# A change to a kernel

A Trainium2 kernel in raw Bass. Each change is traced through the code before it is run; then its result is given, and at the end why.

## The inputs

The reference program's inputs, by name, type and shape:

~~~text
L0_attn_x: float32 [8, 2048, 512]
L0_attn_log_A: float32 [512, 64]
L0_attn_B_param: float32 [512, 64]
L0_attn_C: float32 [512, 64]
L0_attn_D: float32 [512]
L0_ffn_ln_g: float32 [512]
L0_ffn_ln_b: float32 [512]
L0_ffn_w_qkv_l: float32 [512, 1536]
L0_ffn_w_out_l: float32 [512, 512]
L0_ffn_null_q: float32 [512]
L0_ffn_rt_q: float32 [1, 512]
L0_ffn_rt_kv: float32 [1, 512]
L0_ffn_rms_g: float32 [512]
L0_ffn_w_q_h: float32 [512, 512]
L0_ffn_w_kv_h: float32 [512, 8, 128]
L0_ffn_null_kv: float32 [2, 8, 64]
L0_ffn_w_out_h: float32 [512, 512]
~~~

## The kernel

This version passes the check below. Parts that the changes do not touch are left out, as marked.

~~~python
from contextlib import ExitStack
import numpy as np
import concourse.bass as bass
import concourse.mybir as mybir
F32 = mybir.dt.float32
I32 = mybir.dt.int32
U32 = mybir.dt.uint32
BF16 = mybir.dt.bfloat16
F32R = mybir.dt.float32r
ALU = mybir.AluOpType
ACT = mybir.ActivationFunctionType
AX_X = mybir.AxisListType.X
P = 128
BATCH, SEQ, DIM, STATE = 8, 2048, 512, 64
HEADS, DH = 8, 64
HDH = HEADS * DH
QKV = 3 * HDH
WIN = 64
PAIRS = HEADS // 2
CHUNK = P
NCH = SEQ // CHUNK
TILES = BATCH * NCH
KC = DIM // P
DT = 0.1
EPS = 1e-5
N_ITERS = 50
# ... lines 27 to 29 left out
SUB = 16
# ... lines 31 to 35 left out
    def sb(name, shape, dt=dtype):
        return ctx.enter_context(nc.sbuf_tensor(name, shape, dt))
    def ps(name, shape, dt=dtype):
        return ctx.enter_context(nc.psum_tensor(name, shape, dt))
    def sem(name):
        return ctx.enter_context(nc.semaphore(name))
# ... lines 42 to 44 left out
def wait(eng, sem, value):
    if not isinstance(value, int) or value > 0:
        eng.wait_ge(sem, value)
# ... lines 48 to 53 left out
def load_group_part(sp, x, to, done, g, chunks):
    x_v = x.rearrange("b (c p) d -> c p b d", p=P)
    for c in chunks:
        sp.dma_start(to[:, c], x_v[c, :, :, g * P:(g + 1) * P]).then_inc(done, 16)
def prepare_phase(nc, x, log_A, B_param, C, D, keep, kpad, first_group, first_in, new_sem, spent):
# ... lines 59 to 61 left out
    with ExitStack() as ctx:
        sb, ps, _ = open_tensors(nc, ctx)
        def sem(name):
            spent["prepare"].append(new_sem(name))
            return spent["prepare"][-1]
        xin = [sb(f"xin{i}", [P, tiles_per_load, DIM]) for i in range(4)]
# ... lines 68 to 102 left out
        with nc.Block() as block:
            @block.sync
            def _(sp):
                for n, a in enumerate((log_A, B_param, C)):
                    rows = a.rearrange("(h p two) n -> p h (two n)", p=P, two=2)
                    sp.dma_start(raw[:, n], rows).then_inc(par_in, 16)
# ... lines 109 to 172 left out
            def _(v):
# ... lines 174 to 178 left out
                nc.vector.tensor_scalar(abar[:, :], abar[:, :], -1.0, 1.0, ALU.mult, ALU.add).then_inc(dve, 1)
# ... lines 180 to 191 left out
                with v.Fori(0, loads // 4) as t4:
                    for i in range(4):
                        v.wait_ge(x_in[i], t4 * 16 + 16)
                        for n in range(tiles_per_load):
                            nc.vector.bn_stats(bn[:, bass.ds(t4 * 16 + i * tiles_per_load + n, 1), :],
                                               xin[i][:, n, :]).then_inc(stats_done, 1)
# ... lines 198 to 200 left out
                v.wait_ge(stats_done, TILES)
# ... lines 202 to 205 left out
                nc.vector.tensor_tensor(krow[:, :, CHUNK - 1:CHUNK], krow[:, :, CHUNK - 1:CHUNK],
                                        spread(dcol[:, :], [1, KC], [1, 1]), ALU.add).then_inc(krow_made, 1)
FINISH_STEPS = 11
def finish_stats(nc, v, chain, n, bn, mean, rstd, tmp, tmp2, sqrt_done):
# ... lines 210 to 223 left out
    nc.vector.tensor_scalar(tmp[:, :], tmp[:, :], EPS, None, ALU.add).then_inc(sqrt_done, 1)
# ... lines 225 to 230 left out
def conv_phase(nc, x, keep, kpad, x2, first_group, first_in, new_sem, spent):
    COLS = NCH * BATCH
    x2_v = x2.rearrange("b (c p) d -> c p b d", p=P)
    groups = DIM // P
    BANKS = (0, 2, 1, 3)
    with ExitStack() as ctx:
        sb, ps, _ = open_tensors(nc, ctx)
        def sem(name):
            spent["convolution"].append(new_sem(name))
            return spent["convolution"][-1]
        xg = [first_group, sb("xg1", [P, NCH, BATCH, P])]
        xn = [sb(f"xn{i}", [P, SUB, COLS]) for i in range(2)]
# ... lines 243 to 272 left out
        with nc.Block() as block:
# ... lines 274 to 299 left out
            def _(v):
                HALF = SUB // 2
                def normalise(g, sub, it, par, h):
                    src = xg[g % 2][:, :, :, columns(sub * SUB + h * HALF, HALF)].rearrange("p c b d -> p b c d")
                    dst = xn[par][:, h * HALF:(h + 1) * HALF, :]
                    nc.vector.tensor_tensor(dst.rearrange("p d (b c) -> p b c d", c=NCH), src, spread(mean[:, :], [NCH, BATCH], [1, NCH], [0, HALF]),
                                            ALU.subtract).then_inc(norm_step, 1)
                    v.wait_ge(norm_step, it * 2 + h + 1)
                    nc.vector.tensor_tensor(dst, dst, by_column(rstd), ALU.mult).then_inc(normed, 1)
                def add_y(g, sub, f):
                    at = xg[g % 2][:, :, :, columns(sub * SUB, SUB)].rearrange(
                        "p c b (q two) -> p two b c q", two=2)[:, f // 2, :, :, f % 2 * 4:f % 2 * 4 + 4]
                    nc.vector.tensor_tensor(at, ps_y[f][:, :, :].rearrange("p q (b c) -> p b c q", c=NCH), at,
                                            ALU.add).then_inc(y_added, 1)
                def scan(it, par):
# ... lines 315 to 317 left out
                    nc.vector.tensor_tensor_scan(state[par][:, :, :, :].rearrange("p q b c -> p (q b c)"),
                                                 decay_wide[:, :, :, :].rearrange("p q b c -> p (q b c)"),
                                                 ps_state[:, :, :].rearrange("p q n -> p (q n)"),
                                                 0.0, ALU.mult, ALU.add).then_inc(scanned, 1)
# ... lines 322 to 349 left out
            def _(act):
# ... lines 351 to 355 left out
                def keep_tails(it):
                    wait(act, states_summed, it * 2)
                    for h in range(2):
                        act.wait_ge(tails_turned, it * 2 + h + 1)
                        nc.scalar.activation(tail[:, 4 * h:4 * h + 4, :], ps_tail[:, 4 * h:4 * h + 4, :],
                                             ACT.Identity).then_inc(tails_made, 1)
# ... lines 362 to 366 left out
                def turn_toep(it):
                    act.wait_ge(toep_in, it * 16 + 16)
                    nc.scalar.activation(toep[it % 2][:, :, :], toep_back[:, :, ::-1], ACT.Identity).then_inc(toep_made, 1)
# ... lines 370 to 403 left out
            def _(pe):
# ... lines 405 to 425 left out
                def make_y(it, par):
                    pe.wait_ge(toep_made, it + 1)
                    pe.wait_ge(scanned, it + 1)
                    for h in range(2):
                        pair = BANKS[2 * h:2 * h + 2]
# ... lines 431 to 436 left out
                        for i in range(4):
                            for f in pair:
                                q, mine = f % 2 * 4 + i, slice(f // 2 * STATE, (f // 2 + 1) * STATE)
# ... lines 440 to 452 left out
def light_weights_phase(nc, ln_g, ln_b, w_qkv, w_out, null_q, rt_q, rt_kv, w, spent):
    with ExitStack() as ctx:
        sb, ps, sem = open_tensors(nc, ctx)
# ... lines 456 to 471 left out
        with nc.Block() as block:
# ... lines 473 to 477 left out
            def _(sp):
# ... lines 479 to 484 left out
                for row, src in ((null_row[:, :], null_q), (w["rt"][:, 0], rt_q[0]), (w["rt"][:, 1], rt_kv[0])):
                    sp.dma_start(row, bass.AP(tensor=src.tensor, offset=src.offset,
                                              ap=[[0, P], [1, DIM]])).then_inc(rest_in, 16)
# ... lines 488 to 503 left out
            def _(v):
                v.wait_ge(cols_in, 16 * 2)
                nc.vector.tensor_scalar(g_q[:, :], g_col[:, :], DH ** -0.5, None, ALU.mult).then_inc(dve, 1)
# ... lines 507 to 521 left out
                nc.vector.tensor_tensor(w["out_lo"][:, :, :], raw_o[:, :, :], w["out_hi"][:, :, :].bitcast(F32),
                                        ALU.subtract).then_inc(dve, 1)
                v.wait_ge(made, ROW)
                nc.vector.tensor_tensor(w["row"][:, :], ps_row[:, :], null_row[:, :], ALU.add).then_inc(dve, 1)
                v.wait_ge(dve, ROW_KEPT)
            @block.scalar
            def _(act):
# ... lines 529 to 537 left out
                nc.scalar.activation(w["out_hi"][:, :, :], raw_o[:, :, :], ACT.Identity).then_inc(hi_made, 1)
RING = 8
AHEAD = 8
GT = 4
# ... lines 542 to 547 left out
def light_phase(nc, x2, out, w, keep, s_all):
    x2_t = x2.rearrange("b (c p) d -> (b c) p d", p=P)
    out_t = out.rearrange("b (c p) d -> (b c) p d", p=P)
    with ExitStack() as ctx:
        sb, ps, sem = open_tensors(nc, ctx)
        xin = sb("l_xin", [P, AHEAD, DIM])
        xres = sb("l_xres", [P, 2, DIM])
        bn = sb("l_bn", [P, 2, GT, 6])
        dev = sb("l_dev", [P, GT])
        var = sb("l_var", [P, GT])
# ... lines 558 to 565 stand in the diff
        xt_lo = sb("l_xt_lo", [P, KC, RING * P], F32R)
# ... lines 567 to 578 stand in the diff
        ps_s = ps("l_ps_s", [P, 2, PAIRS, 2 * P])
        ps_a = ps("l_ps_a", [P, 512])
        ps_b = ps("l_ps_b", [P, 512])
        ps_c = ps("l_ps_c", [P, 512])
        ps_d = ps("l_ps_d", [P, 512])
# ... lines 584 to 598 stand in the diff
        def windows_of(j):
            if j == 0:
                return ((LO, MAIN), (HI, BOTH))
            if j == NCH - 1:
                return ((LO, BOTH), (HI, MAIN))
            return ((slice(0, P), BOTH),)
        def key_runs(j, win):
            at, end = j % RING * P, RING * P
            if win == 0:
                if j == 0:
                    return [(WIN, at, P)]
                if at == 0:
                    return [(0, end - WIN, WIN), (WIN, 0, P)]
                return [(0, at - WIN, WIN + P)]
# ... lines 613 to 615 left out
        def units(j):
            r = (j + 1) % GT
            if r == 0:
                return (("q", 3, (j - 7) // GT), ("k", 0, (j - 3) // GT), ("k", 1, (j - 3) // GT))
            g = (j - 3 - r) // GT
            if r == 1:
                return (("k", 2, g), ("k", 3, g), ("v", 0, g))
            if r == 2:
                return (("v", 1, g), ("v", 2, g), ("v", 3, g))
            return (("q", 0, g), ("q", 1, g), ("q", 2, g))
        def done(n):
            return min(n, TILES) if isinstance(n, int) else n
        def steps(eng, body):
            for g in range(NCH):
                body(g, g, lambda k, g=g: g - k >= 0)
# ... lines 631 to 637 stand in the diff
            def _(sp):
# ... lines 639 to 649 stand in the diff
                steps(sp, body)
                for i in range(2):
                    sp.wait_ge(res_out[i], 16 * TILES // 2)
            @block.tensor
# ... lines 654 to 664 stand in the diff
                    kind, n, group = what
                    tokens = slice(group % 2 * GROUP, (group % 2 + 1) * GROUP)
                    for k in range(KC):
                        if kind == "v":
                            mine = slice(tokens.start + n * P, tokens.start + (n + 1) * P)
                            left = xt_hi[:, k, mine], xt_lo[:, k, mine]
                            right = w["qkv_hi"][:, k, 2 * HDH:QKV], w["qkv_lo"][:, k, 2 * HDH:QKV]
                        else:
                            at = (HDH if kind == "k" else 0) + n * P
                            left = w["qkv_hi"][:, k, at:at + P], w["qkv_lo"][:, k, at:at + P]
                            right = xt_hi[:, k, tokens], xt_lo[:, k, tokens]
# ... lines 676 to 682 stand in the diff
                    wait(pe, u1_kept, done(g - 3 if (j + 1) % GT == 0 else g - 4))
                    wait(pe, u2_kept, done(g - 3))
                    wait(pe, u3_kept, done(g - 3))
                def scores(j):
                    t = (j - 7) % NCH
                    for pair in range(PAIRS):
                        for h, win in ((0, 0), (1, 1), (0, 1), (1, 0)):
                            rows = slice(h * DH, (h + 1) * DH)
                            for col, key, n in key_runs(t, win):
                                last = nc.tensor.matmul(
                                    ps_s[win * WIN:(win + 1) * WIN, h, pair, col:col + n],
                                    q_t[rows, pair, t % GT * P + win * WIN:t % GT * P + (win + 1) * WIN],
                                    k_t[rows, pair, key:key + n], start=True, stop=True)
                    last.then_inc(s_made, 1)
                def turn_main(bank, j, h, made):
                    for pair in range(PAIRS):
                        last = nc.tensor.transpose(bank[:, pair * P:(pair + 1) * P], prob[j % 2][:, h, pair, MAIN],
                                                   ident[:, :])
                    last.then_inc(made, 1)
                def turn_side(j):
                    for n in range(HEADS):
                        side, cols = prob[j % 2][:, n // PAIRS, n % PAIRS, SIDE], slice(n * WIN, (n + 1) * WIN)
                        if j != NCH - 1:
                            last = nc.tensor.matmul(ps_c[LO, cols], side, ident[:, HI], start=True, stop=True)
# ... lines 707 to 773 stand in the diff
                kind, n, group = what
                if kind == "v":
                    return val[:, (group * GT + n) % RING, :]
                if kind == "k":
                    return k_t[:, n, group % 2 * GROUP:(group % 2 + 1) * GROUP]
                return q_t[:, n, :]
            @block.scalar
            def _(act):
# ... lines 782 to 796 stand in the diff
                def keep_unit(bank, what, kept):
                    if what[0] == "v":
                        nc.scalar.activation(unit_target(what), bank[:, :], ACT.Identity).then_inc(kept, 1)
                    else:
                        nc.scalar.activation(unit_target(what), bank[:, :], ACT.Identity,
                                             bias=w["bias_" + what[0]][:, what[1]:what[1] + 1]).then_inc(kept, 1)
# ... lines 803 to 809 stand in the diff
                    for rows, cols in windows_of(t):
                        for pair in range(PAIRS):
                            last = nc.scalar.activation(
                                prob[t % 2][rows, h, pair, cols], ps_s[rows, h, pair, cols], ACT.Exp,
                                bias=neg_max[rows, t % 2, h, pair:pair + 1],
# ... lines 815 to 837 stand in the diff
                        roots((g - j) + GT * ((j + 4) // GT + 1))
                steps(act, body)
            @block.vector
            def _(v):
# ... lines 842 to 852 stand in the diff
                        nc.vector.tensor_copy(unit_target(what), bank[:, :]).then_inc(kept, 1)
                    else:
                        nc.vector.tensor_scalar(unit_target(what), bank[:, :], w["bias_" + what[0]][:, what[1]:what[1] + 1],
                                                None, ALU.add).then_inc(kept, 1)
                def tile_stats(t, j, passes):
                    wait(v, x_in[j % AHEAD], passes)
                    nc.vector.bn_stats(bn[:, j // GT % 2, j % GT, :], xin[:, j % AHEAD, :]).then_inc(bn_made, 1)
                def stat_chain(at):
                    done = 0
                    def step(ins):
                        nonlocal done
                        done += 1
                        ins.then_inc(stat_step, 1)
                        v.wait_ge(stat_step, at + done)
# ... lines 867 to 884 left out
                def divisors(first, j, at, roots_done):
# ... lines 886 to 890 left out
                    step(nc.vector.tensor_scalar(newton[:, :, :], newton[:, :, :], -0.5, 1.5, ALU.mult, ALU.add))
# ... lines 892 to 894 left out
                    nc.vector.scalar_tensor_tensor(out=keep["rms_scale"][:, one], in0=root[:, 2, :],
                                                   scalar=float(np.float32(DIM ** 0.5)), in1=root[:, 0, :],
                                                   op0=ALU.mult, op1=ALU.mult)
                    step(nc.vector.scalar_tensor_tensor(out=keep["shift2"][:, one], in0=keep["mean2"][:, one], scalar=-1.0,
                                                        in1=root[:, 0, :], op0=ALU.mult, op1=ALU.mult))
                    nc.vector.tensor_tensor(keep["shift23"][:, one], keep["shift2"][:, one], root[:, 1, :],
                                            ALU.mult).then_inc(stats_made, GT)
                STAT_STEPS = 16
                def chain_at(g, j, tiles):
                    return (g - j) * (STAT_STEPS // GT) + (j + tiles) // GT * STAT_STEPS
                def routing_dots(g, j):
# ... lines 906 to 912 stand in the diff
                        at = slice(first, first + NCH) if isinstance(g, int) else bass.ds(first, NCH)
                        wait(v, dot_step, 2 * g + 2)
                        nc.vector.tensor_copy(s_all[:, :, at], dots[:, :, :])
                for t in range(7):
                    tile_stats(t, t, 16)
                squares(0, 0, 0)
# ... lines 919 to 935 stand in the diff
                        for h in range(2):
                            for rows, cols in windows_of(t):
                                last = nc.vector.tensor_reduce(neg_max[rows, t % 2, h, :], ps_s[rows, h, :, cols], AX_X, ALU.max,
                                                               negate=True)
                            last.then_inc(max_made, 1)
# ... lines 941 to 967 stand in the diff
                    if live(-7):
                        tile_stats(g + 7, (j + 7) % NCH, (g - j) * 2 + 16 * ((j + 7) // AHEAD + 1))
                        if j % GT == 0:
                            squares(g + 4, (j + 4) % NCH, chain_at(g, j, 4))
                steps(v, body)
            @block.gpsimd
# ... lines 974 to 984 stand in the diff
                        for h in range(2):
                            mine = prob[t % 2][:, h, :, :]
                            nc.gpsimd.tensor_tensor(mine, mine, spread(inv[:, t % 2, h, :], [1, PAIRS], [0, WIN + P]),
                                                    ALU.mult).then_inc(p_normed, 1)
                steps(pool, body)
ROUTES = 2
ROWS = ROUTES * BATCH
QB, KVB = NQ // P, NKV // P
BIG_BIT = 30
def heavy_weights(nc, ctx, rms_g, w_q, w_kv, null_kv, w_out, null_q, w):
    sb, _, sem = open_tensors(nc, ctx)
    raw_q = sb("hw_raw_q", [P, KC, HDH])
    raw_kv = sb("hw_raw_kv", [P, KC, HEADS, 2, DH])
    raw_parts = sb("hw_raw_parts", [P, 2, KC, HDH])
# ... lines 999 to 1003 left out
    def on_sync(sp):
# ... lines 1005 to 1013 left out
        for row, src in ((w["null_v"][:, :], null_kv[1]), (w["null_row"][:, :], null_q)):
            sp.dma_start(row, bass.AP(tensor=src.tensor, offset=src.offset,
                                      ap=[[0, P], [1, DIM]])).then_inc(loaded, 16)
    def on_gpsimd(pool):
# ... lines 1018 to 1027 left out
        for hi, lo, raw in ((w["q_hi"], w["q_lo"], raw_q[:, :, :]), (w["k_hi"], w["k_lo"], raw_parts[:, 0]),
                            (w["v_hi"], w["v_lo"], raw_parts[:, 1])):
            nc.gpsimd.tensor_tensor(lo[:, :, :], raw, hi[:, :, :].bitcast(F32), ALU.subtract).then_inc(lo_made, 1)
        pool.wait_ge(lo_made, 3)
        nc.gpsimd.tensor_tensor(w["null_k"][DH:P, :, 0], raw_null[DH:P, :], null_hi[DH:P, :].bitcast(F32),
                                ALU.subtract).then_inc(lo_made, 1)
        pool.wait_ge(lo_made, 4)
    def on_scalar(act):
        act.wait_ge(loaded, 16 * LOADS)
        nc.scalar.activation(w["null_k"][0:DH, :, 0], raw_null[0:DH, :], ACT.Identity).then_inc(hi_made, 1)
        nc.scalar.activation(null_hi[DH:P, :], raw_null[DH:P, :], ACT.Identity).then_inc(hi_made, 1)
        act.wait_ge(scaled, 3 * KC + 1)
        nc.scalar.activation(w["q_hi"][:, :, :], raw_q[:, :, :], ACT.Identity).then_inc(hi_made, 1)
        nc.scalar.activation(w["k_hi"][:, :, :], raw_parts[:, 0], ACT.Identity).then_inc(hi_made, 1)
        nc.scalar.activation(w["v_hi"][:, :, :], raw_parts[:, 1], ACT.Identity).then_inc(hi_made, 1)
    return on_sync, on_gpsimd, on_scalar
def routing_phase(nc, s_all, keep, lists, weights):
    COLS = ROWS * NCH
    HI = max(QB, KVB)
    PARTS = 2 + 3 * 3
    with ExitStack() as ctx:
        sb, ps, sem = open_tensors(nc, ctx)
        blocks = sb("r_blocks", [P, P])
        ones = sb("r_ones", [P, P])
        before = sb("r_before", [P, P])
# ... lines 1053 to 1064 left out
        cut = sb("r_cut", [P, ROUTES], U32)
# ... lines 1066 to 1113 left out
        with nc.Block() as block:
# ... lines 1115 to 1187 left out
            def _(act):
# ... lines 1189 to 1204 left out
                def lists_of_two(r2):
                    for par in range(2):
                        row = r2 * 2 + par
                        wait(act, list_made, r2 * 2)
                        nc.scalar.activation(row_what[par][:, :, :, :],
                                             what[:, columns(row * NCH, NCH), :, :], ACT.Identity).then_inc(what_moved, 1)
                    for par in range(2):
                        row = r2 * 2 + par
                        act.wait_ge(list_made, row + 1)
                        nc.scalar.activation(listed[:, columns(row, 1), :, :].rearrange("p o w h -> p (o w h)"),
                                             ps_list[par][:, 0:PARTS * HI], ACT.Identity).then_inc(list_kept, 1)
                each(act, ROWS // 2, lists_of_two)
            @block.vector
            def _(v):
                done = 0
                def step(ins, at=None):
# ... lines 1221 to 1223 left out
                    v.wait_ge(dve, done if at is None else at + done)
                def start_step(r, at=None):
                    step(nc.vector.tensor_tensor(top[:, r:r + 1], s_max[:, r:r + 1], neg_a[:, r:r + 1], ALU.min), at)
                    nc.vector.tensor_scalar(gap[:, r, :], s_t[:, r, :], neg_a[:, r:r + 1], top[:, r:r + 1],
                                            ALU.min, ALU.subtract).then_inc(gap_made[r], 1)
# ... lines 1229 to 1232 left out
                def try_bit(r, at=None):
                    step(nc.vector.tensor_scalar(bit[:, r:r + 1], bit[:, r:r + 1], 1, None, ALU.logical_shift_right), at)
                    step(nc.vector.tensor_tensor(cand[:, r:r + 1], cut[:, r:r + 1], bit[:, r:r + 1], ALU.bitwise_or), at)
                    nc.vector.tensor_scalar(over[:, r, :], score[:, r, :], cand[:, r:r + 1].bitcast(F32), 0.0,
                                            ALU.is_ge, ALU.add, accum_out=sums[:, r:r + 1]).then_inc(counted[r], 1)
# ... lines 1238 to 1258 left out
                with v.Fori(0, N_ITERS - 2) as i:
                    at = i * ITER_STEPS + before_loop
                    done = 0
# ... lines 1262 to 1265 left out
                done = before_loop + done * (N_ITERS - 2)
                for r in range(ROUTES):
                    end_step(r, N_ITERS - 1)
                    nc.vector.tensor_scalar(gap[:, r, :], s_t[:, r, :], neg_a[:, r:r + 1], 0.0,
                                            ALU.subtract, ALU.min).then_inc(gap_made[r], 1)
# ... lines 1271 to 1276 left out
                with v.Fori(0, BIG_BIT - 1) as i:
                    at = i * BIT_STEPS + before_loop
                    done = 0
# ... lines 1280 to 1283 left out
                done = before_loop + done * (BIG_BIT - 1)
# ... lines 1285 to 1367 left out
def heavy_phase(nc, x2, out, w, keep, lists, shared):
# ... lines 1369 to 1373 left out
    KT = NKV // P
# ... lines 1375 to 1378 left out
    with ExitStack() as ctx:
        sb, ps, sem = open_tensors(nc, ctx)
# ... lines 1381 to 1387 left out
        xt_lo = [sb("h_xt_lo0", rows_shape, F32R), nc.alloc_sbuf_tensor_at("h_xt_lo1", rows_shape, F32R, offset=at_probs_t)]
# ... lines 1389 to 1391 left out
        val = sb("h_val", [P, KT, HDH])
# ... lines 1393 to 1402 left out
        res = [sb("h_res", [P, DIM]), shared]
# ... lines 1404 to 1408 left out
        res_out = [sem(f"h_res_out{i}") for i in range(2)]
        doubled = [sem(f"h_doubled{a}") for a in range(PAIRS)]
# ... lines 1411 to 1432 left out
        with nc.Block() as block:
            @block.sync
            def _(sp):
                with sp.Fori(0, BATCH) as b:
                    for a in range(PAIRS):
                        sp.wait_ge(lo_kept, b * ROWT + a + 1)
                        for odd in range(2):
                            mine, other = slice(odd * DH, odd * DH + DH), slice(DH - odd * DH, P - odd * DH)
                            for q2 in (q2_hi, q2_lo):
                                sp.dma_start(q2[other, 2 * a + odd, :].bitcast(F32),
                                             q2[mine, 2 * a + odd, :].bitcast(F32)).then_inc(doubled[a], 16)
            def scatter(pool, t):
                pool.wait_ge(res_made, t + 1)
                nc.gpsimd.indirect_dma_start(
                    out=out_rows, out_offset=bass.IndirectOffsetOnAxis(ap=entry("token", t // QB, t % QB), axis=0),
                    in_=res[t % 2][:, :], in_offset=None, compute_op=ALU.add).then_inc(res_out[t % 2], 16)
            @block.gpsimd
            def _(pool):
# ... lines 1451 to 1459 left out
                for b in range(BATCH):
                    for n in range(b * ROWT + SLOTS, min((b + 1) * ROWT + SLOTS, BATCH * ROWT)):
                        gather(n)
                    for qt in range(QB):
# ... lines 1464 to 1471 left out
                        nc.gpsimd.tensor_copy(inv_wide[:, :].rearrange("p (h d) -> p h d", h=HEADS),
                                              spread(inv[:, qt % 2, :], [1, HEADS], [0, DH])).then_inc(inv_wide_made, 1)
# ... lines 1474 to 1476 left out
                for i in range(2):
                    pool.wait_ge(res_out[i], 16 * BATCH * QB // 2)
            @block.tensor
            def _(pe):
# ... lines 1481 to 1519 left out
                def scores(b, i):
# ... lines 1521 to 1525 left out
                    for half in range(2):
                        cols, rows = slice(half * 512, half * 512 + 512), slice(qt * P, (qt + 1) * P)
# ... lines 1528 to 1540 left out
                def attend(b, pair, half):
                    qt, k = pair // PAIRS, pair % PAIRS
                    pe.wait_ge((pt_kept_dve, pt_kept_act)[half], b * STEPS + 2 * pair + 2)
                    if k == 0 and half == 0:
                        wait(pe, o_read, b * QB + qt)
                    for n in range(half * HALF, (half + 1) * HALF):
                        for odd in range(2):
                            h = 2 * k + odd
                            last = nc.tensor.matmul(ps_o[odd * DH:(odd + 1) * DH, k * P:(k + 1) * P],
                                                    val[:, n, h * DH:(h + 1) * DH], probs_t[(2 * pair + odd) % 4][:, n, :],
                                                    start=(n == 0), stop=(n == KT - 1))
                    last.then_inc(attended, 1)
# ... lines 1553 to 1620 left out
            def _(act):
# ... lines 1622 to 1633 left out
                def keep_hi(b, m, dst, cols, n):
                    act.wait_ge(projected, b * 20 + m + 1)
                    for odd in range(2):
                        mine = slice(odd * DH, odd * DH + DH)
# ... lines 1638 to 1688 left out
            def _(v):
# ... lines 1690 to 1699 left out
                def keep_lo(b, m, n):
                    v.wait_ge(hi_kept, b * ROWT + n + 1)
                    for odd in range(2):
                        mine, other = slice(odd * DH, odd * DH + DH), slice(DH - odd * DH, P - odd * DH)
# ... lines 1704 to 1800 left out
def ssm_then_routed_attention(nc, x, log_A, B_param, C, D, ln_g, ln_b, w_qkv, w_out, null_q, rt_q, rt_kv,
                              rms_g, w_q_h, w_kv_h, null_kv, w_out_h, out):
    kpad = nc.dram_tensor("taps_padded", (DIM, KPAD), F32, kind="Internal").ap()
    x2 = nc.dram_tensor("x2", (BATCH, SEQ, DIM), F32, kind="Internal").ap()
    with ExitStack() as whole:
        sb, _, _ = open_tensors(nc, whole)
# ... lines 1807 to 1816 left out
        sb, _, _ = open_tensors(nc, whole)
# ... lines 1818 to 1825 left out
            w = {"rt": sb("w_rt", [P, ROUTES, DIM]), "row": sb("w_row", [P, DIM])}
# ... lines 1827 to 1831 left out
        sb, _, _ = open_tensors(nc, whole)
# ... lines 1833 to 1855 left out
~~~

## The check

Each version is built for the chip and then run in the instruction-level simulator with its race detector on. The run must end, and the outputs must be finite and agree with the reference within bounds. A version can fail by a data race, a semaphore race, a deadlock, NaN or inf, wrong values, a read of memory that it has not written, or a refusal by the build. The simulator fills memory that was never written with NaN and refuses most reads of bytes that still belong to an earlier tile.

## Change 1, to the kernel above

~~~diff
--- before.py
+++ after.py
@@ -558,8 +558,8 @@
         square = sb("l_square", [P, 3, GT])
         root = sb("l_root", [P, 3, GT])
         newton = sb("l_newton", [P, 3, GT])
-        x2n = sb("l_x2n", [P, 2, DIM])
-        xn = sb("l_xn", [P, 2, DIM])
+        x2n = sb("l_x2n", [P, DIM])
+        xn = sb("l_xn", [P, DIM])
         dot_out = sb("l_dot_out", [P, DIM])
         dots = sb("l_dots", [P, 2, NCH])
         xt_hi = sb("l_xt_hi", [P, KC, RING * P], F32R)
@@ -567,12 +567,13 @@
         q_t = sb("l_q_t", [P, PAIRS, GROUP])
         k_t = sb("l_k_t", [P, PAIRS, RING * P])
         val = sb("l_val", [P, RING, HDH])
+        val_side = sb("l_val_side", [P, 2, HDH])
         prob = [sb(f"l_prob{i}", [P, 2, PAIRS, WIN + P]) for i in range(2)]
         neg_max = sb("l_neg_max", [P, 2, 2, PAIRS])
         total = sb("l_total", [P, 2, 2, PAIRS])
         inv = sb("l_inv", [P, 2, 2, PAIRS])
         pt_main = sb("l_pt_main", [P, 2, PAIRS, P])
-        pt_side = sb("l_pt_side", [P, 2, PAIRS, WIN])
+        pt_side = sb("l_pt_side", [P, 2, PAIRS, P])
         at_hi = sb("l_at_hi", [P, KC, P], F32R)
         at_lo = sb("l_at_lo", [P, KC, P], F32R)
         res = sb("l_res", [P, 2, DIM])
@@ -584,15 +585,16 @@
         x_in = [sem(f"l_x_in{i}") for i in range(AHEAD)]
         xres_in = [sem(f"l_xres_in{i}") for i in range(2)]
         res_out = [sem(f"l_res_out{i}") for i in range(2)]
+        side_in = [sem(f"l_side_in{i}") for i in range(2)]
         (bn_made, stat_step, square_made, root_made, stats_made, zeroed, x_normed, xt_made, xt_hi_kept, xt_kept,
          u1_made, u2_made, u3_made, u1_kept, u2_kept, u3_kept, s_made, max_made, exp_made, inv_made, dot_step,
-         p_normed, x_plus, main0_made, main1_made, side_made, before_made, main0_kept, main1_kept, side_kept, o_made, o_hi_kept, o_kept,
+         p_normed, x_plus, main0_made, main1_made, side_made, main0_kept, main1_kept, side_kept, o_made, o_hi_kept, o_kept,
          out_made, res_made) = (sem("l_" + n) for n in (
              "bn_made stat_step square_made root_made stats_made zeroed x_normed xt_made xt_hi_kept xt_kept "
              "u1_made u2_made u3_made u1_kept u2_kept u3_kept s_made max_made exp_made inv_made dot_step "
-             "p_normed x_plus main0_made main1_made side_made before_made main0_kept main1_kept side_kept o_made o_hi_kept o_kept "
+             "p_normed x_plus main0_made main1_made side_made main0_kept main1_kept side_kept o_made o_hi_kept o_kept "
              "out_made res_made").split())
-        ZEROED = 3
+        ZEROED = 5
         ident = keep["ident"]
         LO, HI = slice(0, WIN), slice(WIN, P)
         SIDE, MAIN, BOTH = slice(0, WIN), slice(WIN, WIN + P), slice(0, WIN + P)
@@ -631,7 +633,7 @@
             with eng.Fori(1, BATCH - 1) as b:
                 for j in range(NCH):
                     body(b * NCH + j, j, lambda k: True)
-            for g in range(TILES - NCH, TILES + 10):
+            for g in range(TILES - NCH, TILES + 11):
                 body(g, g % NCH, lambda k, g=g: 0 <= g - k < TILES)
         with nc.Block() as block:
             @block.sync
@@ -639,11 +641,18 @@
                 for t in range(AHEAD):
                     sp.dma_start(xin[:, t, :], x2_t[t]).then_inc(x_in[t], 16)
                 def body(g, j, live):
-                    if live(9):
-                        wait(sp, res_made, g - 8)
-                        sp.dma_start(out_t[g - 9], res[:, (j - 9) % 2, :]).then_inc(res_out[(j - 9) % 2], 16)
-                    if live(7):
-                        sp.dma_start(xres[:, (j - 7) % 2, :], x2_t[g - 7]).then_inc(xres_in[(j - 7) % 2], 16)
+                    if live(10):
+                        wait(sp, res_made, g - 9)
+                        sp.dma_start(out_t[g - 10], res[:, j % 2, :]).then_inc(res_out[j % 2], 16)
+                    if live(8):
+                        at = (j - 8) % NCH
+                        sp.dma_start(xres[:, j % 2, :], x2_t[g - 8]).then_inc(xres_in[j % 2], 16)
+                        if not live(10):
+                            wait(sp, u1_kept, g - 5)
+                            wait(sp, u2_kept, g - 4)
+                            wait(sp, u3_kept, g - 4)
+                        for keys, tile in ((LO, at if at == NCH - 1 else at + 1), (HI, at if at == 0 else at - 1)):
+                            sp.dma_start(val_side[keys, j % 2, :], val[keys, tile % RING, :]).then_inc(side_in[j % 2], 16)
                     if live(-AHEAD):
                         wait(sp, x_normed, g + 1)
                         sp.dma_start(xin[:, j % AHEAD, :], x2_t[g + AHEAD]).then_inc(x_in[j % AHEAD], 16)
@@ -654,11 +663,10 @@
             def _(pe):
                 def transpose_x(g, j):
                     wait(pe, x_normed, g + 1)
-                    wait(pe, u2_kept, done(g - 3))
-                    if isinstance(g, int) and g < 4:
+                    if isinstance(g, int) and g < 12:
                         wait(pe, xt_kept, g)
                     for k in range(KC):
-                        last = nc.tensor.transpose(ps_a[:, k * P:(k + 1) * P], xn[:, j % 2, k * P:(k + 1) * P],
+                        last = nc.tensor.transpose(ps_c[:, k * P:(k + 1) * P], xn[:, k * P:(k + 1) * P],
                                                    ident[:, :])
                     last.then_inc(xt_made, 1)
                 def unit(bank, what, made):
@@ -676,7 +684,8 @@
                         last = product(nc, bank[:, :], left, right, k == 0, k == KC - 1)
                     last.then_inc(made, 1)
                 def first_unit(g, j):
-                    wait(pe, u3_kept, done(g - 3))
+                    if isinstance(g, int) and g < 12:
+                        wait(pe, u1_kept, g - 4)
                     unit(ps_b, units(j)[0], u1_made)
                 def scores_ready(g, j):
                     wait(pe, exp_made, 2 * (g - 7))
@@ -707,67 +716,62 @@
                         if j != 0:
                             last = nc.tensor.matmul(ps_c[HI, cols], side, ident[:, LO], start=True, stop=True)
                     last.then_inc(side_made, 1)
-                def attend(g, j):
-                    def main(n, last):
-                        h, pair = n % 2, n // 2
-                        return nc.tensor.matmul(ps_d[h * DH:(h + 1) * DH, pair * P:(pair + 1) * P],
-                                                val[:, j % RING, n * DH:(n + 1) * DH], pt_main[:, h, pair, :],
-                                                start=(pair == 0), stop=last and pair == PAIRS - 1, skip_group_check=True)
-                    def beside(n, keys, tile, at, last):
-                        h, pair = n % 2, n // 2
-                        return nc.tensor.matmul(ps_d[h * DH:(h + 1) * DH, pair * P + at:pair * P + at + WIN],
-                                                val[keys, tile % RING, n * DH:(n + 1) * DH], pt_side[keys, h, pair, :],
-                                                start=False, stop=last and pair == PAIRS - 1, skip_group_check=True)
-                    last_tile = j == NCH - 1
-                    for n in range(4):
-                        done_before = main(n, False)
-                    if j != 0:
+                def attend(j):
+                    for keys, probs in ((val[:, j % RING], pt_main), (val_side[:, j % 2], pt_side)):
                         for n in range(HEADS):
-                            done_before = beside(n, HI, j - 1, 0, False)
-                    done_before.then_inc(before_made, 1)
-                    wait(pe, before_made, g - 7)
-                    for n in range(4, HEADS):
-                        last = main(n, last_tile)
-                    if not last_tile:
-                        for n in range(HEADS):
-                            last = beside(n, LO, j + 1, WIN, True)
+                            h, pair = n % 2, n // 2
+                            last = nc.tensor.matmul(ps_d[h * DH:(h + 1) * DH, pair * P:(pair + 1) * P],
+                                                    keys[:, n * DH:(n + 1) * DH], probs[:, h, pair, :],
+                                                    start=(probs is pt_main and pair == 0),
+                                                    stop=(probs is pt_side and pair == PAIRS - 1), skip_group_check=True)
                     last.then_inc(o_made, 1)
                 pe.wait_ge(zeroed, ZEROED)
                 transpose_x(0, 0)
                 def body(g, j, live):
                     if live(4):
+                        wait(pe, main0_kept, g - 8)
                         first_unit(g, j)
-                    if live(7):
-                        scores_ready(g, j)
-                    if live(9):
-                        wait(pe, o_kept, g - 8)
-                        wait(pe, side_kept, g - 8)
+                    if live(10):
+                        wait(pe, o_kept, g - 9)
+                        wait(pe, xt_kept, done(g + 1))
+                        if not live(0):
+                            wait(pe, side_kept, done(g - 8))
                         for k in range(KC):
                             last = product(nc, ps_c[:, :], (at_hi[:, k, :], at_lo[:, k, :]),
                                            (w["out_hi"][:, k, :], w["out_lo"][:, k, :]), k == 0, k == KC - 1)
                         last.then_inc(out_made, 1)
+                    if live(3):
+                        wait(pe, main1_kept, g - 8)
+                        wait(pe, xt_kept, done(g + 1))
+                        if live(7):
+                            scores_ready(g, j)
+                        unit(ps_a, units(j)[1], u2_made)
+                    elif live(7):
+                        scores_ready(g, j)
                     if live(7):
                         scores(j)
+                    if live(9):
+                        t = (j - 9) % NCH
+                        wait(pe, main0_kept, g - 8)
+                        wait(pe, main1_kept, g - 8)
+                        wait(pe, side_kept, g - 8)
+                        wait(pe, u3_kept, done(g - 3))
+                        wait(pe, side_in[(j - 9) % 2], (g - j) * 16 + 32 * ((j - 9) // 2 + 1))
+                        attend(t)
                     if live(8):
                         t = (j - 8) % NCH
                         wait(pe, p_normed, 2 * (g - 7))
-                        wait(pe, res_made, g - 8)
-                        turn_main(ps_c, t, 0, main0_made)
-                        turn_main(ps_d, t, 1, main1_made)
+                        wait(pe, res_made, g - 9)
+                        turn_side(t)
+                        wait(pe, u1_kept, done(g - 3))
+                        turn_main(ps_b, t, 0, main0_made)
+                        wait(pe, u2_kept, done(g - 2))
+                        turn_main(ps_a, t, 1, main1_made)
                     if live(3):
-                        wait(pe, xt_kept, done(g + 1))
-                        unit(ps_a, units(j)[1], u2_made)
-                    if live(8):
-                        wait(pe, main0_kept, g - 7)
-                        turn_side(t)
-                    if live(3):
-                        wait(pe, u1_kept, g - 3)
-                        unit(ps_b, units(j)[2], u3_made)
-                    if live(8):
-                        wait(pe, main1_kept, g - 7)
+                        wait(pe, o_kept, g - 8)
+                        unit(ps_d, units(j)[2], u3_made)
+                    if live(-1):
                         wait(pe, side_kept, g - 7)
-                        attend(g, t)
-                    if live(-1):
                         transpose_x(g + 1, j + 1)
                 steps(pe, body)
             def unit_target(what):
@@ -782,15 +786,15 @@
                 def layernorms(g, j, stats):
                     one = columns(g, 1)
                     wait(act, stats_made, stats)
-                    wait(act, dot_step, 2 * g - 2)
-                    nc.scalar.activation(x2n[:, j % 2, :], xin[:, j % AHEAD, :], ACT.Identity,
+                    wait(act, dot_step, 2 * g)
+                    nc.scalar.activation(x2n[:, :], xin[:, j % AHEAD, :], ACT.Identity,
                                          scale=keep["rstd2"][:, one], bias=keep["shift2"][:, one])
-                    nc.scalar.activation(xn[:, j % 2, :], xin[:, j % AHEAD, :], ACT.Identity,
+                    nc.scalar.activation(xn[:, :], xin[:, j % AHEAD, :], ACT.Identity,
                                          scale=keep["rstd23"][:, one], bias=keep["shift23"][:, one]).then_inc(x_normed, 1)
                 def keep_xt(g, j):
                     wait(act, xt_made, g + 1)
                     nc.scalar.activation(xt_hi[:, :, j % RING * P:(j % RING + 1) * P],
-                                         ps_a[:, :].rearrange("p (k t) -> p k t", k=KC), ACT.Identity).then_inc(xt_hi_kept, 1)
+                                         ps_c[:, :].rearrange("p (k t) -> p k t", k=KC), ACT.Identity).then_inc(xt_hi_kept, 1)
                 def roots(done):
                     wait(act, square_made, done)
                     nc.scalar.activation(root[:, :, :], square[:, :, :], ACT.Sqrt).then_inc(root_made, GT)
@@ -803,7 +807,6 @@
                 act.wait_ge(zeroed, ZEROED)
                 roots(GT)
                 layernorms(0, 0, GT)
-                layernorms(1, 1, GT)
                 keep_xt(0, 0)
                 def exps(g, t, h):
                     wait(act, max_made, 2 * (g - 7) + h + 1)
@@ -815,23 +818,25 @@
                                 accum_out=total[rows, t % 2, h, pair:pair + 1])
                     last.then_inc(exp_made, 1)
                 def body(g, j, live):
-                    if live(-2):
-                        layernorms(g + 2, (j + 2) % NCH, (g - j) + GT * ((j + 2) // GT + 1))
+                    if live(-1):
+                        layernorms(g + 1, (j + 1) % NCH, (g - j) + GT * ((j + 1) // GT + 1))
+                    if live(3):
+                        wait(act, u2_made, g - 2)
+                        if live(7) and (j + 1) % GT in (0, 3):
+                            wait(act, s_made, g - 6)
+                        keep_unit(ps_a, units(j)[1], u2_kept)
+                    if live(9):
+                        wait(act, o_made, g - 8)
+                        nc.scalar.activation(at_hi[:, :, :].rearrange("p k t -> p (k t)"), ps_d[:, :],
+                                             ACT.Identity).then_inc(o_hi_kept, 1)
                     if live(7):
                         exps(g, (j - 7) % NCH, 0)
                     if live(8):
                         wait(act, main1_made, g - 7)
-                        nc.scalar.activation(pt_main[:, 1, :, :].rearrange("p a q -> p (a q)"), ps_d[:, :],
+                        nc.scalar.activation(pt_main[:, 1, :, :].rearrange("p a q -> p (a q)"), ps_a[:, :],
                                              ACT.Identity).then_inc(main1_kept, 1)
-                    if live(3):
-                        wait(act, u2_made, g - 2)
-                        keep_unit(ps_a, units(j)[1], u2_kept)
                     if live(7):
                         exps(g, (j - 7) % NCH, 1)
-                    if live(8):
-                        wait(act, o_made, g - 7)
-                        nc.scalar.activation(at_hi[:, :, :].rearrange("p k t -> p (k t)"), ps_d[:, :],
-                                             ACT.Identity).then_inc(o_hi_kept, 1)
                     if live(-1):
                         keep_xt(g + 1, j + 1)
                     if j % GT == 0 and live(-7):
@@ -842,11 +847,13 @@
                 for buf in prob:
                     nc.vector.memset(buf[:, :, :, :].rearrange("p h a n -> p (h a n)"), 0.0).then_inc(zeroed, 1)
                 nc.vector.memset(dots[:, :, :].rearrange("p r n -> p (r n)"), 0.0).then_inc(zeroed, 1)
+                nc.vector.memset(pt_side[:, :, :, :].rearrange("p h a q -> p (h a q)"), 0.0).then_inc(zeroed, 1)
+                nc.vector.memset(val_side[:, :, :].rearrange("p r n -> p (r n)"), 0.0).then_inc(zeroed, 1)
                 v.wait_ge(zeroed, ZEROED)
                 def keep_xt_lo(g, j):
                     mine = slice(j % RING * P, (j % RING + 1) * P)
                     wait(v, xt_hi_kept, g + 1)
-                    nc.vector.tensor_tensor(xt_lo[:, :, mine], ps_a[:, :].rearrange("p (k t) -> p k t", k=KC),
+                    nc.vector.tensor_tensor(xt_lo[:, :, mine], ps_c[:, :].rearrange("p (k t) -> p k t", k=KC),
                                             xt_hi[:, :, mine].bitcast(F32), ALU.subtract).then_inc(xt_kept, 1)
                 def keep_unit(bank, what, kept):
                     if what[0] == "v":
@@ -906,7 +913,7 @@
                     wait(v, x_normed, g + 1)
                     for r in range(2):
                         wait(v, dot_step, 2 * g + r)
-                        nc.vector.tensor_tensor_reduce(dot_out[:, :], x2n[:, j % 2, :], w["rt"][:, r], 1.0, 0.0,
+                        nc.vector.tensor_tensor_reduce(dot_out[:, :], x2n[:, :], w["rt"][:, r], 1.0, 0.0,
                                                        ALU.mult, ALU.add, dots[:, r, j:j + 1]).then_inc(dot_step, 1)
                     if j == NCH - 1:
                         first = g - j
@@ -919,17 +926,24 @@
                 divisors(0, 0, 0, GT)
                 keep_xt_lo(0, 0)
                 routing_dots(0, 0)
+                def keep_side(j):
+                    for rows, at, cut in ((LO, slice(WIN, P), j == NCH - 1), (HI, slice(0, WIN), j == 0)):
+                        to = pt_side[rows, :, :, at]
+                        if cut:
+                            last = nc.vector.memset(to, 0.0)
+                        else:
+                            last = nc.vector.tensor_copy(to, ps_c[rows, :].rearrange("p (h a q) -> p h a q", h=2, q=WIN))
+                    last.then_inc(side_kept, 1)
                 def body(g, j, live):
                     first_query = units(j)[0][:2] == ("q", 0)
                     if live(4) and not first_query:
                         wait(v, u1_made, g - 3)
                         keep_unit(ps_b, units(j)[0], u1_kept)
-                    if live(9):
-                        wait(v, out_made, g - 8)
-                        wait(v, x_plus, g - 8)
-                        wait(v, res_out[(j - 9) % 2], (g - j) * 8 + 16 * ((j - 9) // 2))
-                        nc.vector.tensor_tensor(res[:, (j - 9) % 2, :], ps_c[:, :], xres[:, (j - 9) % 2, :],
-                                                ALU.add).then_inc(res_made, 1)
+                    if live(10):
+                        wait(v, out_made, g - 9)
+                        wait(v, x_plus, g - 9)
+                        wait(v, res_out[j % 2], (g - j) * 8 + 16 * ((j - 10) // 2))
+                        nc.vector.tensor_tensor(res[:, j % 2, :], ps_c[:, :], xres[:, j % 2, :], ALU.add).then_inc(res_made, 1)
                     if live(7):
                         t = (j - 7) % NCH
                         wait(v, s_made, g - 6)
@@ -941,27 +955,25 @@
                     if live(4) and first_query:
                         wait(v, u1_made, g - 3)
                         keep_unit(ps_b, units(j)[0], u1_kept)
+                    if live(9):
+                        wait(v, o_hi_kept, g - 8)
+                        nc.vector.tensor_tensor(at_lo[:, :, :].rearrange("p k t -> p (k t)"), ps_d[:, :],
+                                                at_hi[:, :, :].bitcast(F32).rearrange("p k t -> p (k t)"),
+                                                ALU.subtract).then_inc(o_kept, 1)
                     if live(8):
+                        wait(v, side_made, g - 7)
+                        keep_side((j - 8) % NCH)
                         wait(v, main0_made, g - 7)
                         nc.vector.tensor_copy(pt_main[:, 0, :, :].rearrange("p a q -> p (a q)"),
-                                              ps_c[:, :]).then_inc(main0_kept, 1)
+                                              ps_b[:, :]).then_inc(main0_kept, 1)
                     if j % GT == 1 and live(-6):
                         divisors(g + 3, j + 3, chain_at(g, j, 3), (g - j) + GT * ((j + 3) // GT + 1))
-                    if live(8):
-                        wait(v, side_made, g - 7)
-                        nc.vector.tensor_copy(pt_side[:, :, :, :].rearrange("p h a q -> p (h a q)"),
-                                              ps_c[:, :]).then_inc(side_kept, 1)
                     if live(3):
                         wait(v, u3_made, g - 2)
-                        keep_unit(ps_b, units(j)[2], u3_kept)
+                        keep_unit(ps_d, units(j)[2], u3_kept)
                     if live(7):
                         wait(v, exp_made, 2 * (g - 6))
                         nc.vector.reciprocal(inv[:, t % 2], total[:, t % 2]).then_inc(inv_made, 1)
-                    if live(8):
-                        wait(v, o_hi_kept, g - 7)
-                        nc.vector.tensor_tensor(at_lo[:, :, :].rearrange("p k t -> p (k t)"), ps_d[:, :],
-                                                at_hi[:, :, :].bitcast(F32).rearrange("p k t -> p (k t)"),
-                                                ALU.subtract).then_inc(o_kept, 1)
                     if live(-1):
                         keep_xt_lo(g + 1, j + 1)
                         routing_dots(g + 1, (j + 1) % NCH)
@@ -974,11 +986,10 @@
             def _(pool):
                 pool.wait_ge(zeroed, ZEROED)
                 def body(g, j, live):
-                    if live(8):
-                        t = g - 8
-                        wait(pool, xres_in[(j - 8) % 2], (g - j) * 8 + 16 * ((j - 8) // 2 + 1))
-                        nc.gpsimd.tensor_tensor(xres[:, (j - 8) % 2, :], xres[:, (j - 8) % 2, :], w["row"][:, :],
-                                                ALU.add).then_inc(x_plus, 1)
+                    if live(9):
+                        at = (j - 9) % 2
+                        wait(pool, xres_in[at], (g - j) * 8 + 16 * ((j - 9) // 2 + 1))
+                        nc.gpsimd.tensor_tensor(xres[:, at, :], xres[:, at, :], w["row"][:, :], ALU.add).then_inc(x_plus, 1)
                     if live(7):
                         t = (j - 7) % NCH
                         wait(pool, inv_made, g - 6)
~~~

### Trace

1. The diff in order.
- `x2n` and `xn` lose their two slots. `val_side` [P,2,HDH] is new and `pt_side` widens to P queries.
- `side_in[0..1]` appears, `before_made` goes, `ZEROED` becomes 5, and the tail runs to `TILES + 11`.
- SP: output moves to live(10), `xres` to live(8), and two SBUF copies fill `val_side`.
- PE: x transposes move to `ps_c`, main turns to `ps_b` and `ps_a`, u3 to `ps_d`; `attend` is 16 full-contraction matmuls at live(9); the body is reordered.
- ACT: layernorms run one tile ahead, u2 and `at_hi` move forward, and banks change.
- DVE: two memsets, `keep_side`, res at live(10), `at_lo` at live(9). Pool: the `xres` add moves to live(9).

2. `ZEROED`: two `prob` buffers, `dots`, `pt_side` and `val_side` give five increments, so every waiter can meet 5. Space: `val_side` adds 4 KiB, `pt_side` 2 KiB, and the dropped slots return 4 KiB. Growth is 2 KiB and the total cannot be formed.

3. Does `xn` with one slot get overwritten early? In body g ACT writes tile g+1. `keep_xt(g)` in body g-1 waited `xt_made` g+1, so the transpose of tile g is over. `x2n` needs both dots of tile g, and `wait(act, dot_step, 2 * g)` with argument g+1 asks for 2g+2. Body 0 needs 2, made by the prologue's `routing_dots(0, 0)`. Closed.

4. Who fills `val` before SP reads it? The v units of tiles 4m-4..4m-1 run in bodies 4m (v0) and 4m+1 (v1, v2, v3). SP in body g reads tiles g-7 and g-9.
- g=8: at=0, tiles 1 and 0, written by body 5. The waits `u1_kept` 3, `u2_kept` 4, `u3_kept` 4 mean body 6 is done.
- g=9: tiles 2 and 0; the waits mean body 7 is done.
- g>=10: only `res_made` g-9. That count comes from DVE body g after PE's out product, and PE in body g-1 had waited on u1, u2 and u3 of recent bodies. Covered transitively.

5. Can a v unit overwrite `val` while a copy reads it? The tightest is tile 4m-1: last copied in body 4m+8, overwritten by v3 in body 4m+9. PE body 4m+9 runs `attend` for tile 4m, waiting `side_in` for copies issued in body 4m+8, before `unit(ps_d, ...)` and `u3_made`. Tile 4m-2 (v2 on ACT, body 4m+9) was copied in 4m+7 and waited for in 4m+8. Closed.

6. `side_in` counts: two copies of 16 give 32 per tile, eight tiles per slot per batch give 256, which is `(g - j) * 16`. At g=9 the wait is 32 on slot 0; g=16 (j=0) gives 256+32*(-5+1)=128, the fourth tile of slot 1, and tile 7 is the fourth. Could the next copy on that slot fill the count? It waits for `res_made` of two bodies later, which follows PE's earlier `attend`. The DMA-sharing hazard in the Trainium skill's DMA page, where another transfer fills a count, does not arise: the wait asks for both copies in full. The same `res_made` protects `val_side` against overwriting under `attend` of tile t-2.

7. `xres` and `res`: slot j%2 holds tile g-8, the earlier occupant g-10 is consumed before `res_made` g-9, waited just above. Pool at g=9 waits 16 on slot 0. DVE at g=10 waits `x_plus` 1 and `res_out` 0; at g=12, `res_out[0]` 16. The last output is g=TILES+9, inside the range.

8. Bank `ps_c`: transposes, out product, side turn.
- Out waits `xt_kept` g+1, so tile g has been read by DVE, which itself waited for ACT.
- The side turn waits `res_made` g-9; at g=8 and 9, live(3) waited `xt_kept`.
- `transpose_x(g + 1)` waits `side_kept` g-7.
- Tail: once no transpose follows, `not live(0)` adds `side_kept` g-8. At g=TILES-1 body TILES-2 still transposed. Closed.

9. Banks `ps_a` and `ps_b`. u1 waits `main0_kept` g-8 and the turn waits `u1_kept` g-3. u2 waits `main1_kept` g-8 and the turn waits `u2_kept` g-2. At g=4..6 u2 has no `u2_kept` wait: may it overwrite u2 of body g-1? `xt_kept` g+1 follows `keep_xt(g)`, queued on ACT after that keep; the Trainium skill's PSUM page calls ScalarE and VectorE queues strict FIFO, and the kernel's `x2n` write is published through the later `x_normed` the same way. Closed on that footing.

10. Bank `ps_d`: u3 waits `o_kept` g-8, `attend` waits `u3_kept` g-3, and out waited `o_kept` g-9. Early u3 at g=4 follows `xt_kept` 5, after DVE's u3 keep of body 3. In `attend`, pair 0 of each h starts its own 64 partitions; later pairs find cleared bits and overwrite, and the side pass adds. This matches the skill's zero-region rule.

11. ACT's u2 keep now precedes the exps. q1 at j=4m+2 overwrites queries that scores of the same body read, and k0 at j=4m+3 overwrites keys of tile 4m-5, still read. The guard `(j + 1) % GT in (0, 3)` waits `s_made` g-6. Scores wait only `u2_kept` g-3, the previous body, so no cycle forms.

12. Deadlock by one steady body. PE: u1, out, u2, scores, `attend`, with waits on body g-1 of others except `u1_kept` g-3 when r is 0, kept first by DVE. ACT: u2, `at_hi`, exps(0) after `max_made`. DVE: res, maxima, late u1 if first query, `at_lo`, then side and main0. PE's turns wait res, u1, u2, all behind work already issued; u3 waits `o_kept`, already reachable. No cycle.

13. Values: `LO` rows of `pt_side` carry queries WIN..P with tile j+1, `HI` rows carry queries 0..WIN with tile j-1, and the other quarters stay zero from the memset. At j=0 and 15 the cut quarter is zeroed and `val_side` gets a finite tile. `pt_main` and `pt_side` are rewritten after turns that follow `attend` on PE. `prob` reuse: ACT waited `main1_made` of tile g-9, and that turn is last on PE.

14. `val_side` copies are SBUF to SBUF with partitions in dim 0; `keep_side` uses DVE on PSUM with fp32, both legal.

15. Weighing: no fault is found. The riskiest new access is the `val` read by SP with no explicit keep waits at g>=10; `wait(sp, res_made, g - 9)` and `attend`'s `side_in` wait close both sides. The remaining doubt is the early u2 and u3 reliance on FIFO completion and the unseen space total. The forecast is a pass.

Verdict before the run: it passes the check (chance of passing: 82 in 100).

### Result

The version passed the check.

## Why change 1 passed

A near version failed with a data race:

~~~text
RaceCondition: Single-core race (core 0)
WRITE(l_q_t) without proper synchronization with prior op READ(l_q_t) which is PE instruction #2565, but this WRITE is only synchronized with PE instructions through #2558.
Prior Instruction I-6067 :  PE Matmult out=[dt.float32@l_ps_s_set+256:[[2048, 64], [1, 192]]] in=[dt.float32@l_k_t_set+1344:[[4096, 64], [1, 192]], dt.float32@l_q_t_set+896:[[2048, 64], [1, 64]]] start_tensor_calc=True stop_tensor_calc=True tile_size=(64, 64) tile_position=(0, 0) 
[cut]
~~~

From that version to this one:

~~~diff
--- before.py
+++ after.py
@@ -648,8 +648,8 @@
                         at = (j - 8) % NCH
                         sp.dma_start(xres[:, j % 2, :], x2_t[g - 8]).then_inc(xres_in[j % 2], 16)
-                        wait(sp, u1_kept, done(g - 5))
-                        wait(sp, u2_kept, done(g - 4))
-                        wait(sp, u3_kept, done(g - 4))
-                        wait(sp, o_made, g - 9)
+                        if not live(10):
+                            wait(sp, u1_kept, g - 5)
+                            wait(sp, u2_kept, g - 4)
+                            wait(sp, u3_kept, g - 4)
                         for keys, tile in ((LO, at if at == NCH - 1 else at + 1), (HI, at if at == 0 else at - 1)):
                             sp.dma_start(val_side[keys, j % 2, :], val[keys, tile % RING, :]).then_inc(side_in[j % 2], 16)
@@ -735,4 +735,6 @@
                         wait(pe, o_kept, g - 9)
                         wait(pe, xt_kept, done(g + 1))
+                        if not live(0):
+                            wait(pe, side_kept, done(g - 8))
                         for k in range(KC):
                             last = product(nc, ps_c[:, :], (at_hi[:, k, :], at_lo[:, k, :]),
@@ -821,4 +823,6 @@
                     if live(3):
                         wait(act, u2_made, g - 2)
+                        if live(7) and (j + 1) % GT in (0, 3):
+                            wait(act, s_made, g - 6)
                         keep_unit(ps_a, units(j)[1], u2_kept)
                     if live(9):
~~~

The change moves ACT's `keep_unit(ps_a, units(j)[1], u2_kept)` ahead of `exps(g, (j - 7) % NCH, 0)`, and PE now issues `unit(ps_a, units(j)[1], u2_made)` before `scores(j)`. So `u2_made` no longer says anything about this body's scores. At `(j + 1) % GT == 3` the unit is ("q", 1), which overwrites pair 1 of `q_t` while `scores(j)` reads the old queries.

The line that keeps it right is `wait(act, s_made, g - 6)`, the count that this body's scores raise. The near version lacks it. Its message names a `l_q_t` read at 896 = 512 + 384, that is pair 1 and `t % GT` = 3, so j % 4 = 2, exactly that case. The read is PE #2565 and the write was ordered only through #2558. The write is not printed; it is likely ACT's q1 keep, the only unit that writes pair 1 of `q_t`.

In the old kernel `keep_unit` stood after `exps(..., 0)`, whose `max_made` wait follows DVE's `s_made` wait. The rule, from the message and the code: a write needs a wait that covers the last read on another engine. The guard's other case, 0, covers k0 over keys of tile 4m-5; no run shows it failing. The near version's other two differences are not tied to its message.

On a chip. No chip run of this version is shown, and a pass in the simulator leaves that open.

The trace in hindsight. Step 11 decided it: it names q1 at j=4m+2 and k0 at j=4m+3, and closes both with the `s_made` g-6 guard. Its numbers recount: body 4m+2 scores tile 4m-5, whose queries stand at `t % GT` = 3, and u2's count in body g is g-2, so g-3 is the previous body. Step 15 ranked the `val` read by SP as the riskiest access; the near version's run failed at `q_t` instead. The pass settles, for the check only, the two doubts of step 15: the early u2 and u3 reuse in step 9 and 10, and the space total that step 2 could not form from the printed lines.

To carry over. When a copy out of PSUM is moved earlier on its engine, list what its target buffer is still read for and which wait, formerly passed on the way, ordered it after that read; check that a new wait takes its place.
